# A change to a kernel

A Trainium2 kernel in raw Bass for eight cores. Each change is traced through the code before it is run; then its result is given, and at the end why.

## The inputs

From the reference program:

~~~python
kernel_name = 'mk_prb_d1_jaxref_4096_2d658f'
~~~

The reference program's inputs, by name, type and shape, before any split over the cores:

~~~text
L0_attn_x: float32 [1, 8192, 4096]
L0_attn_Wq: float32 [4096, 4096]
L0_attn_Wk: float32 [128, 4096]
L0_attn_Wv: float32 [128, 4096]
L0_attn_Wo: float32 [4096, 4096]
L0_ffn_gate_q: int32 [4096, 11008]
L0_ffn_gate_s: float32 [32, 11008]
L0_ffn_up_q: int32 [4096, 11008]
L0_ffn_up_s: float32 [32, 11008]
L0_ffn_down_q: int32 [11008, 4096]
L0_ffn_down_s: float32 [86, 4096]
~~~

## The kernel

This version passes the check below. Parts that the changes do not touch are left out, as marked.

~~~python
import contextlib
import math
import numpy as np
import ml_dtypes
import concourse.bass as bass
import concourse.mybir as mybir
from concourse.bass_utils import run_bass_kernel_spmd
F32 = mybir.dt.float32
BF16 = mybir.dt.bfloat16
I32 = mybir.dt.int32
I16 = mybir.dt.int16
AF = mybir.ActivationFunctionType
ALU = mybir.AluOpType
NCORE = 8
S = 8192
D = 4096
NH = 32
DH = 128
NJ = 32
TOWN = 1024
THALO = 1536
NIC = 86
NHS = 8
NTC = 8
# ... lines 25 to 37 stand in the diff
    rows = np.zeros((NIC, 128), np.int64)
    group = np.zeros((3, 128), np.int64)
# ... lines 40 to 43 left out
    for n, ic in enumerate(ORD):
# ... lines 45 to 56 left out
]
VW = 130
# ... lines 59 to 65 stand in the diff
H_Q = 4
H_O = H_Q + 2 * NH
H_G = H_O + 8 * NHS
H_D = H_G + 4 * NIC
NHALF = H_D + NPH * NHS
PTOFF = []
_c = 0
# ... lines 73 to 85 left out
def o_half(hs, q):
    return 15 * hs + q + 1
def o_bank(hs, tc):
    return 15 * hs + 8 + tc
def d_half(hs, q):
    return 29 * hs + q + 1
def d_bank(hs, tc):
    return 29 * hs + (22 if hs + 1 < NHS else 20) + tc
def d_parts(q):
    ks = list(range(4 * q, min(4 * q + 4, NIC)))
    return [(seg, [k - 4 * q for k in ks if SEG[k] == seg])
# ... lines 97 to 105 stand in the diff
def build_nc():
    nc = bass.Bass("TRN2", target_bir_lowering=False)
    def din(name, shape, dt):
        return nc.dram_tensor(name, shape, dt, kind="ExternalInput").ap()
    t_xs = din("xs", [12, 128, D], F32)
    t_wk = din("wkt", [128, D], F32)
    t_wv = din("wvt", [128, D], F32)
    t_wq = din("wqt", [NH, 128, D], F32)
    t_wo = din("wot", [NHS, 128, NJ * 512], F32)
# ... lines 115 to 128 stand in the diff
    A_XNT = A_WR + 32768
    A_R1 = A_XNT + 65536
# ... lines 131 to 145 stand in the diff
    blend = c1[:, 2 * TOWN:2 * TOWN + 32].bitcast(F32)
    ident = sb("ident_sb", [128, 128], BF16, o); o += 256
    krt = sb("krt", [128, THALO], BF16, o); o += 3072
    vaug = sb("vaug", [128, 12 * VW], BF16, o); o += 3136
    A_QR = o
# ... lines 151 to 164 left out
    A_PT = o
# ... lines 166 to 169 left out
    xnth = [sb("xnth0", [128, NJ * 256], BF16, p),
            sb("xnth1", [128, NJ * 256], BF16, A_R1)]
# ... lines 172 to 179 left out
    rstd = [sb(f"rstd{i}", [128, 1], F32, p + 32 * i) for i in range(2)]
    p += 64
# ... lines 182 to 205 stand in the diff
        def bank(i):
            return ps[:, i * 512:(i + 1) * 512]
        def bankbf(i):
            return bank(i).bitcast(BF16)
        def sem(name):
            return st.enter_context(nc.semaphore(name))
        x_in = [sem(f"x_in{i}") for i in range(NXS)]
        x_in_a = sem("x_in_a")
        c1_in, c2_in, ident_in = sem("c1_in"), sem("c2_in"), sem("ident_in")
        w_in = [sem(f"w_in{i}") for i in range(8)]
        su_in = [sem(f"su_in{i}") for i in range(2)]
        sd_in = [sem(f"sd_in{i}") for i in range(3)]
# ... lines 218 to 224 stand in the diff
        o_made, gu_made, d_made = sem("o_made"), sem("gu_made"), sem("d_made")
        eps_set, piece_stat, stat = sem("eps_set"), sem("piece_stat"), sem("stat")
        recip, shift = sem("recip"), sem("shift")
        copied_v, roped, ones_set = sem("copied_v"), sem("roped"), sem("ones_set")
        blended, dequanted = sem("blended"), sem("dequanted")
        y_made, o_added, d_added = sem("y_made"), sem("o_added"), sem("d_added")
# ... lines 231 to 236 stand in the diff
        for h in range(NH):
            halves += [(t_wq[h][:, c:c + 2048], 2048) for c in (0, 2048)]
# ... lines 239 to 247 stand in the diff
                halves.append((t_dq[hs][:, i0 * 512:i0 * 512 + n], n))
        def w_at(i):
# ... lines 250 to 262 stand in the diff
                dst = wr[i % 8][:, 0:n]
                if i >= H_G:
                    dst = dst.bitcast(I16)
                g.dma_start(dst, src).then_inc(w_in[i % 8], 16)
# ... lines 267 to 270 left out
            for half in range(2):
                g.wait_ge(q_made, 3 + half)
# ... lines 273 to 279 left out
            for i in range(14, H_O + 8):
                h, half = (i - 8 - H_Q) // 2, (i - 8 - H_Q) % 2
                g.wait_ge(q_made, 4 * h + 3 + half)
                load(i)
            for i in range(H_O + 8, H_G + 8):
# ... lines 285 to 293 stand in the diff
                g.wait_ge(d_made, d_half(hs, q) if q < NPH - 1
                          else d_bank(hs, 7))
                load(i)
        def sync_program(y):
# ... lines 298 to 307 left out
            def turn(h, b):
                c = h * TOWN + b * 256
                y.wait_ge(blended, 6 * (4 * h + b) + 6)
                y.dma_start_transpose(
                    at[:, c:c + 256].rearrange("p (q t) -> p q t", t=128),
# ... lines 313 to 365 stand in the diff
                    if i < NHALF:
                        hs2, q2 = (i - H_D) // NPH, (i - H_D) % NPH
                        for n, (seg, _) in enumerate(d_parts(q2)):
                            last = q2 == (10, 20, 21)[seg]
                            if last and hs2 + 1 < NHS:
                                y.wait_ge(dequanted,
# ... lines 372 to 382 stand in the diff
            def wait_copy(n, jb):
                if (n, jb) in XCD:
                    t.wait_ge(copied_v, XCD[(n, jb)])
                else:
                    t.wait_ge(copied_a, XCA[(n, jb)])
            def wait_tile(n):
                for jb in range(4):
                    wait_copy(n, jb)
            def wait_w(i):
                if i < H_G:
                    t.wait_ge(w_in[i % 8], w_at(i))
                else:
                    t.wait_ge(dequanted, DQ[i])
            def turn(n):
                for jb in range(4):
# ... lines 398 to 403 left out
                    if n:
                        wait_copy(n - 1, jb)
                    for k in range(8):
                        j = jb * 8 + k
                        ins = t.transpose(
                            bankbf(b)[:, k * 128:(k + 1) * 128],
                            xnb[n % NXS][:, j * 128:(j + 1) * 128],
# ... lines 411 to 417 stand in the diff
                    wait_w(2)
                    wait_w(3)
                if n in (4, 8):
                    t.wait_ge(v_copied, n // 4)
# ... lines 422 to 437 stand in the diff
            def q_part(h, g):
                ts, half = g // 2, g % 2
# ... lines 440 to 442 left out
                if half == 0 and h:
                    t.wait_ge(roped, 2 * rope_q(h - 1, 2 * ts + 1) + 1)
                for k in range(16):
# ... lines 446 to 452 stand in the diff
                if h == 0:
# ... lines 454 to 505 left out
            def wait_heads(n):
                for b in range(4):
                    t.wait_ge(at_in[b], 16 * n)
# ... lines 509 to 514 left out
            v_part(2)
# ... lines 516 to 524 stand in the diff
            v_part(5)
            q_part(0, 0)
            q_part(0, 1)
            turn(7)
# ... lines 529 to 536 stand in the diff
            turn(9)
            q_part(0, 3)
            v_part(8)
            q_part(1, 0)
# ... lines 541 to 555 stand in the diff
            q_part(1, 2)
# ... lines 557 to 586 left out
            def pass_half(i, ks, nk, lhs, tcs, inc_at):
                for tc in tcs:
                    for k in ks:
                        ins = t.matmul(
                            bank(tc), lhs(k, tc),
                            wr[i % 8][:, k % 4 * 512:k % 4 * 512 + 512],
                            start=(k == 0), stop=(k == nk - 1))
                    if tc in inc_at:
                        ins.then_inc(o_made if nk == NJ else d_made, 1)
# ... lines 596 to 606 left out
            for hs in range(1, NHS):
                for q in range(8):
                    i = H_O + hs * 8 + q
                    ks = range(4 * q, 4 * q + 4)
                    wait_w(i)
                    if q == 0:
                        for tc in every:
                            t.wait_ge(o_added, 8 * (hs - 1) + tc + 1)
                            pass_half(i, ks, NJ, at_lhs, (tc,), (7,))
# ... lines 616 to 683 stand in the diff
                                  every if q == NPH - 1 else (7,))
                if n_half < NPH:
                    wait_w(NHALF - 1)
                    wait_y(range(4 * n_half, NIC))
# ... lines 688 to 695 left out
        def vector_program(v):
            def bn_piece(n, c):
# ... lines 698 to 703 left out
                if c == 7:
                    ins.then_inc(piece_stat, 1)
# ... lines 706 to 708 left out
            def scale(n):
# ... lines 710 to 713 left out
                v.scalar_tensor_tensor(
# ... lines 715 to 726 stand in the diff
                n = src.shape[-1]
# ... lines 728 to 822 left out
            for i in range(4 * NH):
# ... lines 824 to 850 left out
                ins.then_inc(blended, 1)
                v.wait_ge(blended, 6 * i + 5)
                if i >= 2:
                    v.wait_ge(at_in[(i - 2) % 4], 16 * ((i - 2) // 4 + 1))
                for qi in range(2):
                    ins = v.scalar_tensor_tensor(
                        ac[p2][:, qi * 128:(qi + 1) * 128], part(qi, 2),
                        ww[p2][:, 2 * qi + 1:2 * qi + 2], ct[qi][:, :],
                        ALU.mult, ALU.add)
# ... lines 860 to 925 stand in the diff
                add_out(hs, d_made, d_bank, d_added, 32 * NHS)
        def scalar_program(s):
            s.dma_start(ident[:, :], t_ident).then_inc(ident_in, 16)
            def root(n):
                p = n % 2
                s.wait_ge(stat, n + 1)
                s.activation(sd[p][:, :], mv[p][:, 1:2], AF.Sqrt,
                             bias=epst[:, :], scale=1.0).then_inc(rooted, 1)
            def normal(n):
                w = D // 2 if n in (0, 11) else D
                s.wait_ge(shift, n + 1)
                for c in range(0, D, w):
                    if c:
                        s.wait_ge(normed, nrm_at(n, 0))
                    s.activation(
                        xnb[n % NXS][:, c:c + w], xst[n % NXS][:, c:c + w],
# ... lines 942 to 954 stand in the diff
                s.wait_ge(v_made, last_n + 1)
                s.activation(
# ... lines 957 to 959 left out
                    AF.Copy, bias=0.0, scale=1.0).then_inc(v_copied, 1)
            def sigmoid(h, g):
                s.wait_ge(scored, 4 * h + g + 1)
# ... lines 963 to 997 left out
            for i in range(4 * NH):
# ... lines 999 to 1007 left out
                ins.then_inc(weighed, 1)
            def store(dst, hs, added, base):
                for tc in range(NTC):
                    s.wait_ge(added, 8 * hs + tc + 1)
                    s.dma_start(dst[tc][:, hs * 512:(hs + 1) * 512],
                                xo[tc][:, :]).then_inc(xo_io[tc], 16)
            def load(src, hs, base):
                for tc in range(NTC):
                    s.wait_ge(xo_io[tc], base + 32 * hs)
# ... lines 1017 to 1050 stand in the diff
                    load(t_xa, hs + 1, 32 * NHS)
        with nc.Block() as blk:
# ... lines 1053 to 1080 left out
def kernel(L0_attn_x, L0_attn_Wq, L0_attn_Wk, L0_attn_Wv, L0_attn_Wo,
# ... lines 1082 to 1096 left out
    Wo = Wo[FEAT]
    rows, group = _hidden_rows()
# ... lines 1099 to 1110 stand in the diff
        Wq.reshape(NH, DH, NJ, 128).transpose(0, 3, 2, 1).reshape(NH, 128, D))
    wkt = np.ascontiguousarray(
# ... lines 1113 to 1163 left out
~~~

## The check

Each version is built for the chip and then run in the instruction-level simulator with its race detector on. The run must end, and the outputs must be finite and agree with the reference within bounds. A version can fail by a data race, a semaphore race, a deadlock, NaN or inf, wrong values, a read of memory that it has not written, or a refusal by the build. The simulator fills memory that was never written with NaN and refuses most reads of bytes that still belong to an earlier tile.

## Change 1, to the kernel above

~~~diff
--- before.py
+++ after.py
@@ -25,13 +25,14 @@
 SCALE = 1.0 / math.sqrt(DH)
 EPS = 1e-5
 BF16NP = ml_dtypes.bfloat16
-NYA = 32
-NYB = 32
-NYC = NIC - NYA - NYB
-_kept = iter(range(NYA + NYB))
-_streamed = iter(range(NYA + NYB, NIC))
-ORD = [next(_streamed) if n % 4 == 3 or n == NIC - 1 else next(_kept)
-       for n in range(NIC)]
+NPAIR = NIC // 2
+NU = 2 * NPAIR
+NKEPT = 64
+NYC = NIC - NKEPT
+SPOS = [18 + 3 * i for i in range(NYC)]
+_kept = iter(range(NKEPT))
+_streamed = iter(range(NKEPT, NIC))
+ORD = [next(_streamed) if n in SPOS else next(_kept) for n in range(NIC)]
 FEAT = (32 * np.arange(128)[None, :] + np.arange(NJ)[:, None]).reshape(-1)
 SEG = [0] * 42 + [1] * 42 + [2] * 2
 def _hidden_rows():
@@ -59,7 +60,7 @@
 XORD = [2, 3, 4, 5, 6, 7, 8, 9, 0, 1, 10, 11]
 NXS = 4
 NXO = 8
-NYT = 3
+NYT = 2
 NYR = 7
 NFK = 28
 NPH = (NIC + 3) // 4
@@ -97,9 +98,6 @@
             for seg in range(3) if any(SEG[k] == seg for k in ks)]
 DQ = {}
 _c = 0
-for _i in range(H_G, H_D):
-    _c += 1
-    DQ[_i] = _c
 for _i in range(H_D, NHALF):
     _c += len(d_parts((_i - H_D) % NPH))
     DQ[_i] = _c
@@ -115,14 +113,14 @@
     t_gq = din("gqt", [NIC, 128, D], I32)
     t_uq = din("uqt", [NIC, 128, D], I32)
     t_dq = din("dqt", [NHS, 128, NIC * 512], I32)
-    t_su = din("sut", [22, 128, 1024], F32)
+    t_su = din("sut", [NPAIR, 128, 512], F32)
     t_sdn = din("sdt", [NHS, 3, 128, 512], F32)
     t_c1 = din("c1", [128, 2 * TOWN + 32], BF16)
     t_c2 = din("c2", [128, 2 * 512 + 24], BF16)
     t_ident = din("ident", [128, 128], BF16)
     t_y = nc.dram_tensor("y", [NTC, 128, D], F32, kind="ExternalOutput").ap()
     t_xa = nc.dram_tensor("xa", [NTC, 128, D], F32, kind="Internal").ap()
-    t_ysp = nc.dram_tensor("ysp", [NIC - NYA, 128, TOWN], BF16,
+    t_ysp = nc.dram_tensor("ysp", [NPAIR, 128, 2 * TOWN], BF16,
                            kind="Internal").ap()
     BASE = 16512
     A_WR = BASE
@@ -131,15 +129,15 @@
     A_R2 = A_R1 + 65536
     def sb(name, shape, dt, off):
         return nc.alloc_sbuf_tensor_at(name, shape, dt, offset=off)
-    wr = [sb(f"wr{i}", [128, 2048], BF16, A_WR + 4096 * i) for i in range(8)]
+    ring = sb("wr", [128, 8 * 2048], BF16, A_WR)
+    wr = [ring[:, 2048 * i:2048 * (i + 1)] for i in range(8)]
     xnt = sb("xnt", [128, NJ * TOWN], BF16, A_XNT)
-    yb = sb("yb", [128, NYB * TOWN], BF16, A_XNT)
     xst = [sb(f"xst{i}", [128, D], F32, A_R1 + 16384 * i)
            for i in range(NXS)]
     xnb = [sb(f"xnb{i}", [128, D], BF16, A_R1 + 16384 * i)
            for i in range(NXS)]
     at = sb("at", [128, NH * TOWN], BF16, A_R1)
-    ya = sb("ya", [128, NYA * TOWN], BF16, A_R1)
+    fx = [sb(f"fx{i}", [128, 8192], BF16, A_R1 + 16384 * i) for i in range(3)]
     o = A_R2
     c1 = sb("c1_sb", [128, 2 * TOWN + 32], BF16, o); o += 4160
     cosq, sinq = c1[:, 0:TOWN], c1[:, TOWN:2 * TOWN]
@@ -182,24 +180,28 @@
     nmr = [sb(f"nmr{i}", [128, 1], F32, p + 32 * i) for i in range(2)]
     p += 64
     assert p <= A_PT + 24576
-    xo = [sb(f"xo{i}", [128, 512], F32,
-             A_PT + 2048 * i if i < 6 else A_QR + 2048 * (i - 6))
-          for i in range(NXO)]
-    su = [sb(f"su{i}", [128, 1024], F32, A_R2 + 4096 * i) for i in range(2)]
-    f = A_QR + 4096
-    sdn = [sb(f"sdn{i}", [128, 512], F32, f + 2048 * i) for i in range(3)]
-    f += 2048 * 3
-    assert A_R2 + 8192 + 2048 <= A_QR and f + 2048 <= A_PT
-    f2 = A_PT + 12288
-    sg = [sb(f"sg{i}", [128, TOWN], F32, f2 + 4096 * i) for i in range(2)]
-    f2 += 8192
-    yt = [sb(f"yt{i}", [128, TOWN], BF16,
-             f2 + 2048 * i if i < 2 else f) for i in range(NYT)]
-    assert f2 + 4096 <= A_PT + 24576
-    yc = [sb(f"yc{i}", [128, TOWN], BF16,
-             A_R2 + 8192 if i == 0 else
-             A_R2 + 2048 * (i - 1) if i < 5 else
-             A_PT + 12288 + 2048 * (i - 5)) for i in range(NYR)]
+    A_SUM = A_R2 + 4096
+    A_XO = A_SUM + 24576
+    A_SD = A_XO + 16384
+    assert A_SD + 2048 <= 229344
+    xo = [sb(f"xo{i}", [128, 512], F32, A_XO + 2048 * i) for i in range(NXO)]
+    su = [sb(f"su{i}", [128, 512], F32, A_R2 + 2048 * i) for i in range(2)]
+    w67 = [sb(f"w67_{i}", [128, 4096], BF16, A_SUM + 12288 * i)
+           for i in range(2)]
+    w1 = [sb(f"w1_{i}", [128, 2048], BF16, A_SUM + 12288 * i + 8192)
+          for i in range(2)]
+    sg = sb("sg", [128, 2 * TOWN], F32, A_XO)
+    yt = [sb(f"yt{i}", [128, 2 * TOWN], BF16, A_XO + 8192 + 4096 * i)
+          for i in range(NYT)]
+    snap = sb("snap", [128, 1536], F32, A_R1 + 49152)
+    cc = sb("cc", [128, 2 * TOWN], F32, A_R1 + 49152 + 6144)
+    sdn = [sb(f"sdn{i}", [128, 512], F32,
+              A_R2 + 2048 * (i - 1) if i else A_SD) for i in range(3)]
+    yk = [sb(f"yk{i}", [128, 8192], BF16, a) for i, a in enumerate(
+        (A_XNT + 32768, A_R1 + 16384, A_XNT, A_XNT + 49152, A_R1,
+         A_XNT + 16384, A_R1 + 32768, A_R1 + 49152))]
+    yc = [sb(f"yc{i}", [128, TOWN], BF16, A_SUM + 2048 * i)
+          for i in range(NYR)]
     st = contextlib.ExitStack()
     with st:
         ps = st.enter_context(nc.psum_tensor("ps", [128, 4096], F32))
@@ -218,7 +220,7 @@
         at_in = [sem(f"at_in{i}") for i in range(4)]
         xo_io = [sem(f"xo_io{i}") for i in range(NXO)]
         y_out = [sem(f"y_out{i}") for i in range(NYT)]
-        yb_in = [sem(f"yb_in{i}") for i in range(4)]
+        yk_in = [sem(f"yk_in{i}") for i in range(NKEPT // 4)]
         yc_in = [sem(f"yc_in{i}") for i in range(NYR)]
         turned, v_made, k_made = sem("turned"), sem("v_made"), sem("k_made")
         q_made, scored, av_made = sem("q_made"), sem("scored"), sem("av_made")
@@ -231,6 +233,8 @@
         rooted, normed, copied_a = sem("rooted"), sem("normed"), sem("copied_a")
         v_copied, sigmoided = sem("v_copied"), sem("sigmoided")
         weighed, siluted = sem("weighed"), sem("siluted")
+        formed, prepped = sem("formed"), sem("prepped")
+        snapped, joined = sem("snapped"), sem("joined")
         halves = []
         for src in (t_wk, t_wv):
             halves += [(src[:, c:c + 2048], 2048) for c in (0, 2048)]
@@ -239,9 +243,10 @@
         for hs in range(NHS):
             halves += [(t_wo[hs][:, c:c + 2048], 2048)
                        for c in range(0, NJ * 512, 2048)]
-        for ic in range(NIC):
-            for src in (t_gq, t_uq):
-                halves += [(src[ic][:, c:c + 2048], 2048) for c in (0, 2048)]
+        for u in range(NU):
+            for ic in (u // 2 * 2, u // 2 * 2 + 1):
+                halves += [((t_gq, t_uq)[u % 2][ic][:, c:c + 2048], 2048)
+                           for c in (0, 2048)]
         for hs in range(NHS):
             for i0 in range(0, NIC, 4):
                 n = 512 * min(4, NIC - i0)
@@ -250,13 +255,48 @@
             return 16 * (i // 8 + 1)
         def x_at(n):
             return 16 * (n // NXS + 1)
-        def x_place(n):
+        def xcol(j, t):
+            return ((j // 16 * 2 + t // 512) * 16 + j % 16) * 512 + t % 512
+        def x_tile(n, j):
             ti = XORD[n]
             if 2 <= ti < 10:
-                return xnt, TOWN, (ti - 2) * 128
-            return xnth[ti // 10], 256, (ti % 2) * 128
-        def y_spilled(ic):
-            return 16 * ((ic - NYA) // NYT + 1)
+                c = xcol(j, (ti - 2) * 128)
+                return xnt[:, c:c + 128]
+            c = j * 256 + ti % 2 * 128
+            return xnth[ti // 10][:, c:c + 128]
+        def x_dest(n, jb):
+            ti = XORD[n]
+            if 2 <= ti < 10:
+                c, w, t = xcol(jb * 8, (ti - 2) // 4 * 512), 512, (ti - 2) % 4
+                dst = xnt
+            else:
+                c, w, t, dst = jb * 8 * 256, 256, ti % 2, xnth[ti // 10]
+            return dst[:, c:c + 8 * w].rearrange("p (j t) -> p j t", t=w)[
+                :, :, t * 128:t * 128 + 128]
+        def x_block(i):
+            return xnt[:, 8192 * i:8192 * (i + 1)]
+        FORM = {1: fx[0][:, :], 2: fx[1][:, :], 3: x_block(0), 4: x_block(3),
+                5: x_block(2), 6: x_block(1), 7: fx[2][:, :]}
+        ORDER = (5, 2, 3, 4, 1, 6, 7)
+        BANK = {5: 0, 2: 1, 4: 2, 3: 3, 1: 4, 7: 5, 6: 6}
+        BLOCK = ((2, 0), (1, 3))
+        def unit(u):
+            return (H_G + 4 * u) % 8
+        def operand(u, m):
+            s = unit(u)
+            return {5: lambda: wr[s + 3], 2: lambda: wr[s],
+                    3: lambda: wr[s + 2], 4: lambda: wr[s + 1],
+                    1: lambda: w1[u % 2][:, :],
+                    6: lambda: w67[u % 2][:, 0:2048],
+                    7: lambda: w67[u % 2][:, 2048:4096]}[m]()
+        def gu_at(u, m):
+            return 7 * u + ORDER.index(m) + 1
+        def y_spilled(p):
+            return 16 * (p // NYT + 1)
+        def kept_place(k, tc):
+            ic = ORD[k]
+            c = (ic % 8 // 2 * 4 + BLOCK[ic % 2][tc // 4]) * 512 + tc % 4 * 128
+            return yk[ic // 8][:, c:c + 128]
         def gpsimd_program(g):
             def load(i):
                 src, n = halves[i]
@@ -285,9 +325,16 @@
                 hs, q = (i - 8 - H_O) // 8, (i - 8 - H_O) % 8
                 g.wait_ge(o_made, o_half(hs, q) if q < 7 else o_bank(hs, 7))
                 load(i)
-            for i in range(H_G + 8, H_D + 8):
-                m, half = (i - 8 - H_G) // 2, (i - 8 - H_G) % 2
-                g.wait_ge(gu_made, 3 * m + 2 + half)
+            for u in range(2, NU):
+                g.wait_ge(gu_made, gu_at(u - 2, 3))
+                load(H_G + 4 * u + 2)
+                load(H_G + 4 * u + 3)
+                g.wait_ge(gu_made, gu_at(u - 2, 4))
+                load(H_G + 4 * u)
+                load(H_G + 4 * u + 1)
+            for i in range(H_D, H_D + 8):
+                if i % 4 == 0:
+                    g.wait_ge(gu_made, gu_at(NU - 2 + (i - H_D) // 4, 4))
                 load(i)
             for i in range(H_D + 8, NHALF):
                 hs, q = (i - 8 - H_D) // NPH, (i - 8 - H_D) % NPH
@@ -313,53 +360,64 @@
                     ac[b % 2][:, :]).then_inc(at_in[b], 16)
             for i in range(4 * (NH - 1)):
                 turn(i // 4, i % 4)
-                if i == 4 * (NH - 1) - 2:
-                    y.wait_ge(av_made, 4 * (NH - 2) + 4)
-                    y.wait_ge(scored, 4 * (NH - 1) + 4)
-                    for tc in range(NTC):
-                        y.dma_start(xo[tc][:, :], t_xs[2 + tc][:, 0:512]
-                                    ).then_inc(xo_io[tc], 16)
             for b in range(4):
                 turn(NH - 1, b)
             y.wait_ge(av_made, 4 * NH)
             y.wait_ge(sigmoided, 4 * NH)
             for b in range(4):
                 y.wait_ge(at_in[b], 16 * NH)
+            for tc in range(NTC):
+                y.dma_start(xo[tc][:, :], t_xs[2 + tc][:, 0:512]
+                            ).then_inc(xo_io[tc], 16)
             y.wait_ge(o_made, o_bank(0, 7))
-            for g in range(2):
-                y.dma_start(su[g][:, :], t_su[g]).then_inc(su_in[g], 16)
-            for seg in range(3):
+            for p in range(2):
+                y.dma_start(su[p][:, :], t_su[p]).then_inc(su_in[p], 16)
+            y.dma_start(sdn[0][:, :], t_sdn[0, 0]).then_inc(sd_in[0], 16)
+            for tc in range(NTC):
+                y.wait_ge(o_added, 8 * (NHS - 1) + tc + 1)
+                y.dma_start(t_xa[tc][:, (NHS - 1) * 512:NHS * 512],
+                            xo[tc][:, :]).then_inc(xo_io[tc], 16)
+            def spill(p):
+                y.wait_ge(y_made, p + 1)
+                y.dma_start(t_ysp[p], yt[p % NYT][:, :]
+                            ).then_inc(y_out[p % NYT], 16)
+            def fetch(n):
+                ic = NKEPT + n % NYC
+                b0, b1 = sorted(BLOCK[ic % 2])
+                y.dma_start(
+                    yc[n % NYR][:, :].rearrange("p (a t) -> p a t", t=512),
+                    t_ysp[ic // 2].rearrange("p (a t) -> p a t", t=512)[
+                        :, b0:b1 + 1:b1 - b0, :]
+                ).then_inc(yc_in[n % NYR], 16)
+            def reload(m):
+                for e in range(2):
+                    p = 4 * m + 2 * e
+                    y.dma_start(
+                        yk[m][:, e * 4096:(e + 1) * 4096].rearrange(
+                            "p (a t) -> p a t", t=2 * TOWN),
+                        t_ysp[p:p + 2].rearrange("a p t -> p a t")
+                    ).then_inc(yk_in[2 * m + e], 16)
+            for p in range(NPAIR):
+                if p + 2 < NPAIR:
+                    y.wait_ge(prepped, 5 * (2 * p + 1) + 2)
+                    y.dma_start(su[p % 2][:, :], t_su[p + 2]
+                                ).then_inc(su_in[p % 2], 16)
+                if p:
+                    spill(p - 1)
+            y.wait_ge(prepped, 5 * (NU - 1) + 2)
+            for seg in (1, 2):
                 y.dma_start(sdn[seg][:, :], t_sdn[0, seg]
                             ).then_inc(sd_in[seg], 16)
-            def spill(ic):
-                y.wait_ge(y_made, 2 * ic + 2)
-                y.dma_start(t_ysp[ic - NYA], yt[ic % NYT][:, :]
-                            ).then_inc(y_out[ic % NYT], 16)
-            def fetch(n):
-                ic = NYA + NYB + n % NYC
-                y.wait_ge(y_out[ic % NYT], y_spilled(ic))
-                y.dma_start(yc[n % NYR][:, :], t_ysp[ic - NYA]
-                            ).then_inc(yc_in[n % NYR], 16)
-            for ic in range(NIC):
-                for which in range(2):
-                    for i in (H_G + 4 * ic + 2 * which + 4,
-                              H_G + 4 * ic + 2 * which + 5):
-                        g = (i - H_G) // 16 + 2
-                        if (i - H_G) % 16 == 15 and g < 22:
-                            y.wait_ge(dequanted, DQ[i])
-                            y.dma_start(su[g % 2][:, :], t_su[g]
-                                        ).then_inc(su_in[g % 2], 16)
-                    if which == 0 and ic > NYA:
-                        spill(ic - 1)
-                    if which == 0 and ic == NIC - 1:
-                        fetch(0)
-                        y.wait_ge(dequanted, DQ[H_D - 1])
-                        for n in range(1, 5):
-                            fetch(n)
-                        y.wait_ge(y_made, 2 * (NIC - 2) + 2)
-                        fetch(5)
-                        fetch(6)
-            spill(NIC - 1)
+            for p in (NPAIR - 3, NPAIR - 2):
+                y.wait_ge(y_out[p % NYT], y_spilled(p))
+            for m in range(7):
+                y.wait_ge(gu_made, gu_at(NU - 1, ORDER[m]))
+                reload(m)
+            spill(NPAIR - 1)
+            reload(7)
+            for n in range(NYR):
+                fetch(n)
+            y.wait_ge(y_out[(NPAIR - 1) % NYT], y_spilled(NPAIR - 1))
             for hs in range(NHS):
                 for q in range(NPH if hs + 1 < NHS else NPH - 3):
                     i = H_D + hs * NPH + q + 4
@@ -372,11 +430,14 @@
                                           DQ[i] - len(d_parts(q2)) + n + 1)
                                 y.dma_start(sdn[seg][:, :], t_sdn[hs2 + 1, seg]
                                             ).then_inc(sd_in[seg], 16)
-                    n = hs * NYC + q + NYR
-                    if n < NHS * NYC:
-                        y.wait_ge(d_made, d_half(hs, q) if q < NPH - 1
-                                  else d_bank(hs, 7))
-                        fetch(n)
+                    for k in range(4 * q, min(4 * q + 4, NIC)):
+                        if k not in SPOS:
+                            continue
+                        n = hs * NYC + SPOS.index(k) + NYR
+                        if n < NHS * NYC:
+                            y.wait_ge(d_made, d_half(hs, q) if q < NPH - 1
+                                      else d_bank(hs, 7))
+                            fetch(n)
             for tc in range(NTC):
                 y.wait_ge(xo_io[tc], 64 * NHS)
         def tensor_program(t):
@@ -411,7 +472,6 @@
                             ident[:, :])
                     ins.then_inc(turned, 1)
             def v_part(n, b=3):
-                src, w, c = x_place(n)
                 c0 = n % 4 % (4 if n < 8 else 2) * 128
                 wait_tile(n)
                 if n == 0:
@@ -422,16 +482,21 @@
                 for j in range(NJ):
                     ins = t.matmul(
                         bank(b)[:, c0:c0 + 128],
-                        src[:, j * w + c:j * w + c + 128],
+                        x_tile(n, j),
                         wr[2 + j // 16][:, j % 16 * 128:j % 16 * 128 + 128],
                         start=(j == 0), stop=(j == NJ - 1))
                 ins.then_inc(v_made, 1)
-            def k_half(src, w, c, n, half, b=2):
+            def own(ts):
+                return lambda j: xnt[:, xcol(j, ts * 512):
+                                     xcol(j, ts * 512) + 512]
+            def halo(side):
+                return lambda j: xnth[side][:, j * 256:j * 256 + 256]
+            def k_half(x, n, half, b=2):
                 for j in range(half * 16, half * 16 + 16):
                     ins = t.matmul(
                         bank(b)[:, 0:n],
                         wr[half][:, (j % 16) * 128:(j % 16 + 1) * 128],
-                        src[:, j * w + c:j * w + c + n],
+                        x(j),
                         start=(j == 0), stop=(j == NJ - 1))
                 if half == 1:
                     ins.then_inc(k_made, 1)
@@ -446,7 +511,7 @@
                     j = half * 16 + k
                     ins = t.matmul(
                         bank(ts)[:, :], wr[i % 8][:, k * 128:(k + 1) * 128],
-                        xnt[:, j * TOWN + ts * 512:j * TOWN + ts * 512 + 512],
+                        own(ts)(j),
                         start=(j == 0), stop=(j == NJ - 1))
                 ins.then_inc(q_made, 1)
             def scores(h, g):
@@ -516,9 +581,9 @@
             v_part(3)
             turn(4)
             wait_w(0)
-            k_half(xnt, TOWN, 0, 512, 0)
+            k_half(own(0), 512, 0)
             wait_w(1)
-            k_half(xnt, TOWN, 0, 512, 1)
+            k_half(own(0), 512, 1)
             turn(5)
             v_part(4)
             turn(6)
@@ -529,8 +594,8 @@
             v_part(6)
             wait_tile(7)
             t.wait_ge(roped, 2 * ROPE_K[0] + 1)
-            k_half(xnt, TOWN, 512, 512, 0)
-            k_half(xnt, TOWN, 512, 512, 1)
+            k_half(own(1), 512, 0)
+            k_half(own(1), 512, 1)
             turn(8)
             v_part(7)
             q_part(0, 2)
@@ -541,15 +606,15 @@
             turn(10)
             v_part(9)
             t.wait_ge(roped, 2 * ROPE_K[1] + 1)
-            k_half(xnth[0], 256, 0, 256, 0)
-            k_half(xnth[0], 256, 0, 256, 1)
+            k_half(halo(0), 256, 0)
+            k_half(halo(0), 256, 1)
             q_part(1, 1)
             turn(11)
             scores(0, 0)
             wait_tile(11)
-            k_half(xnth[1], 256, 0, 256, 0, 5)
+            k_half(halo(1), 256, 0, 5)
             scores(0, 1)
-            k_half(xnth[1], 256, 0, 256, 1, 5)
+            k_half(halo(1), 256, 1, 5)
             scores(0, 2)
             v_part(10, 6)
             v_part(11, 6)
@@ -616,68 +681,73 @@
                     else:
                         pass_half(i, ks, NJ, at_lhs, every,
                                   every if q == 7 else (7,))
-            for ic in range(NIC):
-                par = ic % 2
-                for which in range(2):
-                    i0 = H_G + ic * 4 + which * 2
-                    for ts in range(2):
-                        b = 4 * par + 2 * which + ts
-                        for half in range(2):
-                            i = i0 + half
-                            if ts == 0:
-                                wait_w(i)
-                            if half == 0:
-                                if ic < 2:
-                                    t.wait_ge(o_added, 8 * (NHS - 1) + b + 1)
-                                elif which == 0:
-                                    t.wait_ge(siluted, 2 * (ic - 2) + ts + 1)
-                                else:
-                                    t.wait_ge(y_made, 2 * (ic - 2) + ts + 1)
-                            for k in range(16):
-                                j = half * 16 + k
-                                ins = t.matmul(
-                                    bank(b),
-                                    wr[i % 8][:, k * 128:(k + 1) * 128],
-                                    xnt[:, j * TOWN + ts * 512:
-                                        j * TOWN + ts * 512 + 512],
-                                    start=(j == 0), stop=(j == NJ - 1))
-                            if ts == 1 or half == 1:
-                                ins.then_inc(gu_made, 1)
+            for u in range(NU):
+                for m in ORDER:
+                    if u == 0:
+                        t.wait_ge(o_added, 8 * (NHS - 1) + BANK[m] + 1)
+                    elif m == 5:
+                        t.wait_ge(snapped, 3 * u - 2)
+                    elif m == 2:
+                        t.wait_ge(snapped, 3 * u)
+                    elif m == 3:
+                        t.wait_ge(joined, 4 * u - 2)
+                    elif m == 1:
+                        t.wait_ge(joined, 4 * u - 1)
+                    elif m == 6:
+                        t.wait_ge(joined, 4 * u)
+                    if m == 5:
+                        t.wait_ge(prepped, 5 * u + 1)
+                        if u == 0:
+                            t.wait_ge(formed, 5)
+                    elif m == 2:
+                        t.wait_ge(prepped, 5 * u + 2)
+                    elif m == 3:
+                        t.wait_ge(prepped, 5 * u + 5)
+                    w, x = operand(u, m), FORM[m]
+                    for k in range(16):
+                        ins = t.matmul(
+                            bank(BANK[m]),
+                            w[:, k * 128:(k + 1) * 128],
+                            x[:, k * 512:(k + 1) * 512],
+                            start=(k == 0),
+                            stop=(k == 15))
+                    ins.then_inc(gu_made, 1)
             for hs in range(NHS):
                 def lhs(k, tc, hs=hs):
-                    ic = ORD[k]
-                    if ic < NYA:
-                        src, c = ya, ic * TOWN
-                    elif ic < NYA + NYB:
-                        src, c = yb, (ic - NYA) * TOWN
-                    else:
-                        n = hs * NYC + ic - NYA - NYB
-                        src, c = yc[n % NYR], 0
-                    return src[:, c + tc * 128:c + tc * 128 + 128]
+                    if k in SPOS:
+                        n = hs * NYC + SPOS.index(k)
+                        blocks = BLOCK[ORD[k] % 2]
+                        c = 512 * (blocks[tc // 4] > min(blocks))
+                        c += tc % 4 * 128
+                        return yc[n % NYR][:, c:c + 128]
+                    return kept_place(k, tc)
                 def wait_y(ks):
                     for k in ks:
-                        ic = ORD[k]
-                        if ic >= NYA + NYB:
-                            n = hs * NYC + ic - NYA - NYB
+                        if k in SPOS:
+                            n = hs * NYC + SPOS.index(k)
                             t.wait_ge(yc_in[n % NYR], 16 * (n // NYR + 1))
-                        elif ic >= NYA and hs == 0:
-                            t.wait_ge(yb_in[(ic - NYA) // 8], 16)
+                        elif hs == 0:
+                            t.wait_ge(yk_in[ORD[k] // 4], 16)
                 n_half = NPH if hs + 1 < NHS else NPH - 3
                 for q in range(n_half):
                     i = H_D + hs * NPH + q
                     ks = range(4 * q, min(4 * q + 4, NIC))
                     wait_w(i)
                     wait_y(ks)
-                    if q == 0:
+                    if hs == 0 and q == 0:
+                        t.wait_ge(snapped, 3 * NU)
+                        t.wait_ge(joined, 4 * NU - 2)
+                        pass_half(i, ks, NIC, lhs, range(4), ())
+                        wait_w(i + 1)
+                        wait_y(range(4, 8))
+                        pass_half(i + 1, range(4, 8), NIC, lhs, range(4), ())
+                        t.wait_ge(joined, 4 * NU)
+                        pass_half(i, ks, NIC, lhs, range(4, 8), (7,))
+                    elif hs == 0 and q == 1:
+                        pass_half(i, ks, NIC, lhs, range(4, 8), (7,))
+                    elif q == 0:
                         for tc in every:
-                            if hs:
-                                t.wait_ge(d_added, 8 * (hs - 1) + tc + 1)
-                            elif tc % 4 < 2:
-                                t.wait_ge(siluted, 2 * (NIC - 2 + tc // 4)
-                                          + tc % 2 + 1)
-                            else:
-                                t.wait_ge(y_made, 2 * (NIC - 2 + tc // 4)
-                                          + tc % 2 + 1)
+                            t.wait_ge(d_added, 8 * (hs - 1) + tc + 1)
                             pass_half(i, ks, NIC, lhs, (tc,), (7,))
                     else:
                         pass_half(i, ks, NIC, lhs, every,
@@ -715,12 +785,10 @@
                     nmr[p][:, :], mv[p][:, 0:1], -1.0, rstd[p][:, :],
                     ALU.mult, ALU.mult).then_inc(shift, 1)
             def x_copy(n, jb):
-                dst, w, off = x_place(n)
                 b = (5, 6, 7, 4)[jb]
                 v.wait_ge(turned, 4 * n + jb + 1)
                 v.tensor_copy(
-                    dst[:, :].rearrange("p (j t) -> p j t", t=w)[
-                        :, jb * 8:(jb + 1) * 8, off:off + 128],
+                    x_dest(n, jb),
                     bankbf(b).rearrange("p (j t) -> p j t", t=128)
                 ).then_inc(copied_v, 1)
             def rope_a(r, src, cos, sin):
@@ -860,66 +928,116 @@
                 ins.then_inc(blended, 1)
                 if hr < NH:
                     q_rope_b(hr, pr)
+            def form(m, x, y, op, after=None):
+                if after is not None:
+                    v.wait_ge(o_made, o_half(NHS - 1, after))
+                v.tensor_tensor(FORM[m], x, y, op).then_inc(formed, 1)
+            def times_scale(w, s):
+                m, c = w.shape[-1], s.shape[-1]
+                return v.scalar_tensor_tensor(
+                    w.rearrange("p (a c) -> p a c", c=c),
+                    w.bitcast(I16).rearrange("p (a c) -> p a c", c=c),
+                    -8.0, s.unsqueeze(1).broadcast_to([128, m // c, c]),
+                    ALU.add, ALU.mult)
+            def scale_tiles(u):
+                s, c = unit(u) * 2048, u % 2 * 256
+                scales = su[u // 2 % 2]
+                v.wait_ge(su_in[u // 2 % 2], 16 * (u // 4 + 1))
+                for half in (2, 3, 0, 1):
+                    i = H_G + 4 * u + half
+                    v.wait_ge(w_in[i % 8], w_at(i))
+                    if half == 3:
+                        times_scale(ring[:, s + 4096:s + 8192],
+                                    scales[:, c + 128:c + 256]
+                                    ).then_inc(prepped, 1)
+                    if half == 1:
+                        times_scale(ring[:, s:s + 4096],
+                                    scales[:, c:c + 128]
+                                    ).then_inc(prepped, 1)
+            def sum_tiles(u):
+                s = unit(u) * 2048
+                if u >= 2:
+                    v.wait_ge(gu_made, 7 * (u - 2) + 7)
+                v.wait_ge(prepped, 5 * u + 2)
+                v.tensor_tensor(w67[u % 2][:, :], ring[:, s:s + 4096],
+                                ring[:, s + 4096:s + 8192], ALU.add
+                                ).then_inc(prepped, 1)
+                v.tensor_tensor(w1[u % 2][:, :], ring[:, s:s + 2048],
+                                ring[:, s + 6144:s + 8192], ALU.add
+                                ).then_inc(prepped, 1)
+                inner = ring[:, s + 2048:s + 6144].rearrange(
+                    "p (a c) -> p a c", c=2048)
+                outer = ring[:, s:s + 8192].rearrange(
+                    "p (a c) -> p a c", c=2048)[:, 0:4:3, :]
+                v.wait_ge(prepped, 5 * u + 3)
+                v.tensor_tensor(inner, inner, outer, ALU.subtract
+                                ).then_inc(prepped, 1)
+            mid, ends = cc[:, 0:TOWN], cc[:, TOWN:2 * TOWN]
+            def join_mid(u):
+                v.wait_ge(snapped, 3 * u + 3)
+                v.wait_ge(gu_made, max(gu_at(u, 3), gu_at(u, 4)))
+                if u % 2:
+                    v.wait_ge(siluted, u // 2 + 1)
+                elif u:
+                    v.wait_ge(y_made, u // 2)
+                v.tensor_tensor(mid, ps[:, 1024:2048], snap[:, 0:1024],
+                                ALU.add).then_inc(joined, 1)
+                v.tensor_tensor(ends, ps[:, 1024:2048], snap[:, 512:1536],
+                                ALU.subtract).then_inc(joined, 1)
+            def join_ends(u):
+                p = u // 2
+                two = ends.rearrange("p (a c) -> p a c", c=512)
+                v.wait_ge(gu_made, gu_at(u, 1))
+                v.wait_ge(joined, 4 * u + 2)
+                v.tensor_tensor(
+                    two, bank(BANK[1]).unsqueeze(1).broadcast_to(
+                        [128, 2, 512]), two, ALU.add).then_inc(joined, 1)
+                v.wait_ge(gu_made, 7 * u + 7)
+                v.wait_ge(joined, 4 * u + 3)
+                v.tensor_tensor(ends, ps[:, 2560:3584], ends, ALU.add
+                                ).then_inc(joined, 1)
+                if u % 2:
+                    if p >= NYT:
+                        v.wait_ge(y_out[p % NYT], y_spilled(p - NYT))
+                    v.wait_ge(joined, 4 * u + 4)
+                    v.tensor_tensor(yt[p % NYT][:, :], sg[:, :], cc[:, :],
+                                    ALU.mult).then_inc(y_made, 1)
             def dequant(i):
                 if i >= NHALF:
                     return
-                n = halves[i][1]
                 v.wait_ge(w_in[i % 8], w_at(i))
-                if i < H_D:
-                    ic, which = (i - H_G) // 4, (i - H_G) // 2 % 2
-                    g, c = ic // 4, which * 512 + ic % 4 * 128
-                    v.wait_ge(su_in[g % 2], 16 * (g // 2 + 1))
-                    todo = [(wr[i % 8][:, 0:n], su[g % 2][:, c:c + 128])]
-                else:
-                    hs, q = (i - H_D) // NPH, (i - H_D) % NPH
-                    todo = []
-                    for seg, a in d_parts(q):
-                        v.wait_ge(sd_in[seg], 16 * (hs + 1))
-                        todo.append((wr[i % 8][:, a[0] * 512:
-                                               (a[-1] + 1) * 512],
-                                     sdn[seg][:, :]))
-                for w, s in todo:
-                    m, c = w.shape[-1], s.shape[-1]
-                    v.scalar_tensor_tensor(
-                        w.rearrange("p (a c) -> p a c", c=c),
-                        w.bitcast(I16).rearrange("p (a c) -> p a c", c=c),
-                        -8.0, s.unsqueeze(1).broadcast_to([128, m // c, c]),
-                        ALU.add, ALU.mult).then_inc(dequanted, 1)
+                hs, q = (i - H_D) // NPH, (i - H_D) % NPH
+                for seg, a in d_parts(q):
+                    v.wait_ge(sd_in[seg], 16 * (hs + 1))
+                    times_scale(wr[i % 8][:, a[0] * 512:(a[-1] + 1) * 512],
+                                sdn[seg][:, :]).then_inc(dequanted, 1)
             def add_out(hs, made, made_at, added, base):
                 for tc in range(NTC):
                     v.wait_ge(xo_io[tc], base + 32 * hs + 16)
                     v.wait_ge(made, made_at(hs, tc))
                     v.tensor_tensor(xo[tc][:, :], bank(tc), xo[tc][:, :],
                                     ALU.add).then_inc(added, 1)
+            a11, a21, a12, a22 = (x_block(i) for i in range(4))
             for hs in range(NHS):
                 if hs == NHS - 1:
-                    for i in range(H_G, H_G + 4):
+                    form(1, a11, a22, ALU.add, 1)
+                    form(2, a21, a22, ALU.add, 3)
+                    form(6, a21, a11, ALU.subtract)
+                    scale_tiles(0)
+                    sum_tiles(0)
+                    form(7, a12, a22, ALU.subtract, 5)
+                    form(5, a11, a12, ALU.add)
+                add_out(hs, o_made, o_bank, o_added, 0)
+            for u in range(NU):
+                if u + 1 < NU:
+                    scale_tiles(u + 1)
+                else:
+                    for i in range(H_D, H_D + 4):
                         dequant(i)
-                add_out(hs, o_made, o_bank, o_added, 0)
-            for ic in range(NIC):
-                par = ic % 2
-                for which in range(2):
-                    i0 = H_G + ic * 4 + which * 2
-                    dequant(i0 + 4)
-                    if i0 + 5 < H_D + 4:
-                        dequant(i0 + 5)
-                    if which == 0:
-                        continue
-                    for ts in range(2):
-                        v.wait_ge(siluted, 2 * ic + ts + 1)
-                        v.wait_ge(gu_made, 3 * (2 * ic + 1) + 1 + 2 * ts)
-                        if ic < NYA:
-                            dst = ya[:, ic * TOWN + ts * 512:
-                                     ic * TOWN + ts * 512 + 512]
-                        else:
-                            dst = yt[ic % NYT][:, ts * 512:ts * 512 + 512]
-                            if ic - NYT >= NYA:
-                                v.wait_ge(y_out[ic % NYT],
-                                          y_spilled(ic - NYT))
-                        v.tensor_tensor(
-                            dst, sg[par][:, ts * 512:(ts + 1) * 512],
-                            bank(4 * par + 2 + ts), ALU.mult
-                        ).then_inc(y_made, 1)
+                join_mid(u)
+                if u + 1 < NU:
+                    sum_tiles(u + 1)
+                join_ends(u)
             for hs in range(NHS):
                 for q in range(NPH if hs + 1 < NHS else NPH - 3):
                     dequant(H_D + hs * NPH + q + 4)
@@ -942,13 +1060,11 @@
                         AF.Identity, bias=nmr[n % 2][:, :],
                         scale=rstd[n % 2][:, :]).then_inc(normed, 1)
             def x_copy(n, *jbs):
-                dst, w, off = x_place(n)
                 for jb in jbs:
                     b = (5, 6, 7, 4)[jb]
                     s.wait_ge(turned, 4 * n + jb + 1)
                     s.activation(
-                        dst[:, :].rearrange("p (j t) -> p j t", t=w)[
-                            :, jb * 8:(jb + 1) * 8, off:off + 128],
+                        x_dest(n, jb),
                         bankbf(b).rearrange("p (j t) -> p j t", t=128),
                         AF.Copy, bias=0.0, scale=1.0).then_inc(copied_a, 1)
             def v_copy(last_n, n, kc, b=3):
@@ -1017,34 +1133,34 @@
                     s.dma_start(xo[tc][:, :],
                                 src[tc][:, hs * 512:(hs + 1) * 512]
                                 ).then_inc(xo_io[tc], 16)
-            for hs in range(NHS):
+            for hs in range(NHS - 1):
                 store(t_xa, hs, o_added, 0)
-                if hs + 1 < NHS:
-                    load(t_xs[2:10], hs + 1, 0)
-            for b in range(4):
-                s.wait_ge(at_in[b], 16 * NH)
-            for ic in range(NIC):
-                par = ic % 2
-                for ts in range(2):
-                    s.wait_ge(gu_made, 3 * (2 * ic) + 1 + 2 * ts)
-                    if ic >= 2:
-                        s.wait_ge(y_made, 2 * (ic - 2) + ts + 1)
-                    s.activation(
-                        sg[par][:, ts * 512:(ts + 1) * 512],
-                        bank(4 * par + ts), AF.Silu, bias=0.0, scale=1.0
-                    ).then_inc(siluted, 1)
-            for tc in range(NTC):
-                s.wait_ge(xo_io[tc], 32 * NHS)
+                load(t_xs[2:10], hs + 1, 0)
+            def keep(u, m, *cols):
+                s.wait_ge(gu_made, gu_at(u, m))
+                for c in cols:
+                    s.activation(snap[:, c:c + 512], bank(BANK[m]),
+                                 AF.Identity, bias=0.0, scale=1.0
+                                 ).then_inc(snapped, 1)
+            for u in range(NU):
+                p = u // 2
+                if u:
+                    s.wait_ge(joined, 4 * u - 2)
+                keep(u, 5, 512)
+                keep(u, 2, 0, 1024)
+                if u % 2:
+                    if p == 0:
+                        for tc in range(NTC):
+                            s.wait_ge(xo_io[tc], 32 * NHS)
+                    s.wait_ge(joined, 4 * u)
+                    if p:
+                        s.wait_ge(y_made, p)
+                    s.activation(sg[:, :], cc[:, :], AF.Silu, bias=0.0,
+                                 scale=1.0).then_inc(siluted, 1)
+            s.wait_ge(y_made, NPAIR)
+            for p in (NPAIR - 2, NPAIR - 1):
+                s.wait_ge(y_out[p % NYT], y_spilled(p))
             load(t_xa, 0, 32 * NHS)
-            s.wait_ge(gu_made, 6 * NIC)
-            for q in range(4):
-                for ic in range(NYA + 8 * q + 5, NYA + 8 * q + 8):
-                    s.wait_ge(y_out[ic % NYT], y_spilled(ic))
-                s.dma_start(
-                    yb[:, q * 8 * TOWN:(q + 1) * 8 * TOWN].rearrange(
-                        "p (a t) -> p a t", t=TOWN),
-                    t_ysp[8 * q:8 * q + 8].rearrange("a p t -> p a t")
-                ).then_inc(yb_in[q], 16)
             for hs in range(NHS):
                 store(t_y, hs, d_added, 32 * NHS)
                 if hs + 1 < NHS:
@@ -1099,12 +1215,11 @@
     hid = rows.reshape(-1)
     gate_q, up_q = gate_q[FEAT][:, hid], up_q[FEAT][:, hid]
     down_q = down_q[hid][:, FEAT]
-    sut = np.zeros((22, 128, 2, 4, 128), np.float32)
+    sut = np.zeros((NPAIR, 128, 2, 2, 128), np.float32)
     for which, s in enumerate((gate_s, up_s)):
-        s = np.repeat(s[:, hid], 4, axis=0).reshape(128, NIC, 128)
-        for ic in range(NIC):
-            sut[ic // 4, :, which, ic % 4] = s[:, ic]
-    sut = sut.reshape(22, 128, 1024)
+        s = np.repeat(s[:, hid], 4, axis=0).reshape(128, NPAIR, 2, 128)
+        sut[:, :, which] = s.transpose(1, 0, 2, 3)
+    sut = sut.reshape(NPAIR, 128, 512)
     sdt = np.ascontiguousarray(
         down_s[:, FEAT][group].reshape(3, 128, NHS, 512).transpose(2, 0, 1, 3))
     wqt = np.ascontiguousarray(
~~~

### Trace

1. Hunks in diff order:
- Constants: `NPAIR`=43, `NU`=86, `NKEPT`=64, `NYC`=22, `SPOS`=18,21..81. `NYT` becomes 2 and `DQ` starts at `H_D`.
- DRAM: `t_su` and `t_ysp` become per pair.
- SBUF: `ring`, `fx`, `w67`, `w1`, `snap`, `cc`, `yk`; `xo`, `su`, `sdn`, `sg`, `yt`, `yc` move.
- Semaphores: `yk_in`, `formed`, `prepped`, `snapped`, `joined`. Gate/up halves are reordered per unit.
- Helpers: `xcol`, `x_dest`, `FORM`, `ORDER`, `BANK`, `BLOCK`.
- Gpsimd: loads follow `gu_at`.
- Sync: xo loads later, last `t_xa` stores, spills per pair, reloads, fetches.
- Tensor: seven products per unit; the first down slice is split.
- Vector: forms, scales, sums, joins.
- Scalar: snapshots, Silu on `cc`.
- Host: scale layout.

2. Algebra. `x_block` 0..3 are (k0,t0), (k0,t1), (k1,t0), (k1,t1), named a11, a21, a12, a22. Slots s..s+3 hold B11, B21, B12, B22. `FORM` gives a11+a22, a21+a22, a11, a22, a11+a12, a21-a11, a12-a22 for products 1 to 7. `inner` minus `outer` (blocks 0 and 3) gives B21-B11 and B12-B22; `w67` gives B11+B12 and B21+B22; `w1` gives B11+B22. These are Strassen's operands. `snap` = [M2,M5,M2] and banks 2,3 = [M4,M3], so `mid` = [C21,C12] and `ends` = [M4-M5, M3-M2]. Adding M1 and banks 5,6 = [M7,M6] yields [C11,C22]. `BLOCK = ((2, 0), (1, 3))` names exactly these places.

3. Do the in-place forms destroy a needed input? The order is 1, 2, 6, 7, 5. Block 1 is overwritten after form 2 has read it, and block 2 after form 7. Form 5 still reads an intact a11. The x layout agrees among writer `x_dest`, readers `x_tile` and `own`: for j=16, t=512 all use ((1*2+1)*16)*512.

4. `fx` lies over `at`. `fx[0]` covers heads 0..7, consumed by halves q=0,1 if the unseen `at_lhs` indexes by head; `form(1, ..., 1)` waits for 107 = `o_half(7,1)`. `fx[1]` waits for q=3, `fx[2]` for q=5. Heads 24..30 are overwritten by `snap` and `cc`, whose first writes wait for products issued after the whole O pass. The skill's TensorE page says matmuls complete in program order, so those reads are over.

5. Space. `A_R2` = 16512+32768+65536+65536 = 180352. `A_SUM` = 184448, `A_XO` = 209024, `A_SD` = 225408, end 227456, below 229344. `snap` plus `cc` takes 6144+8192 = 14336 of 16384 bytes. `yc` takes 14336 of the 24576 at `A_SUM`.

6. Could xo or su land on live attention data? The xo loads now follow `av_made`, `sigmoided` and all four `at_in` at their final counts. The vector's writes to `w67` follow `o_made`, reached only after the tensor passed attention. Some buffers there have unprinted addresses, but every printed attention consumer precedes these waits.

7. Weight ring. `unit(0)`=132%8=4 and `unit(1)`=0. Unit u's upper slots are reloaded after `gu_at(u-2, 3)`: M5 and M3 are done, and M3 had waited for `prepped` 5u'+5, so the vector reads are done also. The lower slots wait for M4, after M2. `H_D`=476 starts at slot 4, that of unit 84, and waits for its M4; `H_D+4` waits for unit 85.

8. `prepped` on the vector runs scale(0) 2, sum(0) 3, scale(1) 2, sum(1) 3: five per unit. M5 waits 5u+1 and reads s+3; M2 waits 5u+2 and reads s; neither slot is altered by the sums. `inner` waits 5u+3, after `w67` is written. `w67[u % 2]` reuse waits `7 * (u - 2) + 7`. Scale columns: u%2*256 plus 128 for the second chunk matches `sut` [which, e].

9. PSUM reuse. For u=1: M5 needs `snapped` 1, M2 needs 3, M3 needs `joined` 2 (banks 2,3 read; M4 follows in order), M1 needs 3, M6 and then M7 need 4. These are the reads of unit 0's banks 0, 1, 2-3, 4, 5-6. At u=0 each bank waits for its own `o_added`. Each vector instruction has one PSUM input, as the skill's PSUM page requires.

10. Does the loop lock up at an odd u? Scalar needs `joined` 4u-2, keeps M5 and M2, waits `joined` 4u from the previous unit, then runs Silu. Vector `join_mid(u)` waits for that Silu after finishing `join_ends(u-1)`. Tensor's M5 and M2 of u need only the scale tiles done in vector trip u-1. No cycle. The same waits protect `cc`: Silu before up overwrites it, and `y_made` before the next gate does.

11. `sg` and `yt` lie on xo. At p=0 scalar waits `xo_io` 256: eight loads and eight stores of 16, the last store from sync. Silu follows, and `join_mid(1)` waits `siluted` 1 before the first `yt` write.

12. Spills: pair p waits `y_out` of p-2; sync issues spill(p-2) in trip p-1, after scales of unit 2p-1, which vector makes in trip 2p-2. After pair 41 both `y_out` counts are 336; pair 42 brings slot 0 to 352, which is `y_spilled(42)`. `su` pair p+2 waits for `prepped` of unit 2p+1's scales; `sdn[1]` and `sdn[2]` wait for the last scales.

13. Reloads: m=0..6 overwrite block 2, `fx1`, block 0, block 3, `fx0`, block 1, `fx2`, the moving operands in `ORDER`, each after its last product in unit 85. m=7 overwrites `snap` and `cc` after spill(42) waits `y_made` 43. `yk_in[2m+e]` covers pairs 4m+2e and the next, agreeing with `ORD[k] // 4`.

14. Fetch slices: even chunk 0:3:2, odd 1:4:2; `lhs` takes the second block when `blocks[tc // 4]` is the larger. For even, t0 is block 2, at offset 512. Refill n+7 waits for the half that used n. The last slice needs idx<15, k≤60, q=15, inside its 19 trips.

15. First down slice: banks 0..3 start after `snapped` 258 and `joined` 342, banks 4..7 after 344. Both halves still raise `d_made` once, at bank 7, so `d_half(0,0)`=1 and `d_half(0,1)`=2 hold. `dequant(H_D..H_D+3)` needs only `sdn[0]`, loaded early. The scalar reload of xo waits `y_made` 43 and both last `y_out` counts.

16. Numerics: operand sums are rounded to bf16, and products and joins stay fp32. This adds a few bf16 roundings, modest against the already bf16 operands and y; the exact bound is not printed.

17. No fault remains. The riskiest new access is the reload over operands of the last unit, closed by `y.wait_ge(gu_made, gu_at(NU - 1, ORDER[m]))`. Residual risk lies in the tolerance and unprinted addresses. The forecast is that the version should pass.

Verdict before the run: it passes the check (chance of passing: 83 in 100).

### Result

The version passed the check. It also gave the right result on a Trainium2 chip.

## Why change 1 passed

A near version failed with a data race:

~~~text
RaceCondition: Single-core race (core 0)
WRITE(cc_114) without proper synchronization with prior op READ(cc_114) which is Activation instruction #572, but this WRITE is only synchronized with Activation instructions through #571.
Prior Instruction I-33666 : ACT Activation out=[dt.float32@sg_110_set:[[2048, 128], [1, 2048]]] in=[dt.float32@cc_114_set:[[2048, 128], [1, 2048]], 0, 1, 0] func=ActivationFunctionType.Silu  update:S[siluted]++1
Current Instruction I-29688 : DVE TensorTensor out=[dt.float32@cc_114_set:[[2048, 128], [1, 1024]]] in=[dt.float32@ps_set+1024:[[4096, 128], [1, 1024]], dt.float32@snap_113_set:[[1536, 128], [1, 1024]]] op=AluOpType.add  update:S[joined]++1
~~~

From that version to this one:

~~~diff
--- before.py
+++ after.py
@@ -280,5 +280,5 @@
         ORDER = (5, 2, 3, 4, 1, 6, 7)
         BANK = {5: 0, 2: 1, 4: 2, 3: 3, 1: 4, 7: 5, 6: 6}
-        BLOCK = ((2, 1), (0, 3))
+        BLOCK = ((2, 0), (1, 3))
         def unit(u):
             return (H_G + 4 * u) % 8
@@ -978,5 +978,5 @@
                 v.wait_ge(gu_made, max(gu_at(u, 3), gu_at(u, 4)))
                 if u % 2:
-                    v.wait_ge(siluted, u // 2)
+                    v.wait_ge(siluted, u // 2 + 1)
                 elif u:
                     v.wait_ge(y_made, u // 2)
@@ -998,5 +998,4 @@
                                 ).then_inc(joined, 1)
                 if u % 2:
-                    v.wait_ge(siluted, p + 1)
                     if p >= NYT:
                         v.wait_ge(y_out[p % NYT], y_spilled(p - NYT))
~~~

It holds because every reuse of the single `cc` buffer is ordered. At odd `u`, scalar runs Silu over all of `cc` (the gate result) and `join_mid(u)` then overwrites its first half, `mid`, with the up result. Vector must therefore wait for this pair's Silu. `v.wait_ge(siluted, u // 2 + 1)` does that: at u=1 it asks for 1, the first Silu.

The near version asked for `u // 2`, which is 0 at u=1 and one Silu short at every odd unit. Its message fits exactly: the DVE add into `cc` from `ps_set+1024` and `snap` (the `mid` write) is ordered with Activation only through #571, while Silu is #572. The `siluted, p + 1` wait that stood before the product came after `mid` and `ends` had been written, so it protected `sg` but not `cc`. The passing version drops it, because the earlier wait already asks for the same count (`p` is `u // 2`).

The `BLOCK` hunk repairs a second fault, which the race message does not report. `mid` holds [C21, C12], so `((2, 1), (0, 3))` would have read those two blocks in each other's place and given wrong values. It plays no part in the race on `cc`.

The rule comes from the message and the code: a write needs a wait that covers the earlier read on another engine. The skill's big-picture page says likewise that engines run in parallel and meet only through semaphores.

At even `u`, `y_made` at `u // 2` protects `cc`.

The trace in hindsight. The forecast was right. Step 10 decided it: it named the Silu that `join_mid(u)` awaits and said the same waits protect `cc`, which is where the near version broke. It did not write out the count, `u // 2 + 1`; step 11 did, as `siluted` 1 for u=1. Step 2 checked the places in `BLOCK`, the near version's other fault. One phrase is too narrow: step 10 says that M5 and M2 of u need only the scale tiles, but they also wait for `snapped` 3u-2 and 3u. Those are the previous unit's snapshots, so its finding of no cycle stands. Recounted and confirmed: `joined` 342 and 344, `snapped` 258, `y_out` 336 and 352, SBUF end 227456.

Step 4 rests on the unseen `at_lhs`, step 6 on unprinted addresses, and step 16 is a guess about tolerance. The pass settles all three for the simulator check; the chip's right result supports the values there. Step 17 called the reload the riskiest access; the near run points to `cc` instead.

To carry over. When a change replaces per-parity buffers by one buffer reused for gate and up, check that the wait before the overwrite counts the current reader, not the previous one, and stands before the first write.
